# A change to a kernel

A Trainium2 kernel in raw Bass. Each change is traced through the code before it is run; then its result is given, and at the end why.

## The inputs

The reference program's inputs, by name, type and shape:

~~~text
x: float32 [8, 1024, 64]
adj: float32 [1024, 1024]
L0_gnn_H: float32 [1024, 64]
L0_gnn_W: float32 [64, 64]
L0_gnn_W_ind: float32 [64, 64]
L0_gnn_a_node: float32 [64]
L0_gnn_a_gn: float32 [64]
L0_gnn_a_ge: float32 [64]
L0_gnn_fcW: float32 [64, 128]
L0_gnn_fcb: float32 [128]
L0_gnn_av: float32 [128]
L1_gnn_node_embeddings: float32 [1024, 16]
L1_gnn_Wq: float32 [64, 64]
L1_gnn_bq: float32 [64]
L1_gnn_Wk: float32 [64, 64]
L1_gnn_bk: float32 [64]
L1_gnn_Wv: float32 [64, 64]
L2_gnn_embedding: float32 [1024, 16]
L2_gnn_weight: float32 [16, 3, 64, 64]
L2_gnn_bias: float32 [16, 64]
L3_gnn_net_params: float32 [8192]
~~~

## The kernel

This version passes the check below. Parts that the changes do not touch are left out, as marked.

~~~python
from contextlib import ExitStack
import concourse.bass as bass
from concourse import mybir
F32 = mybir.dt.float32
F32R = mybir.dt.float32r
BF16 = mybir.dt.bfloat16
I32 = mybir.dt.int32
ALU = mybir.AluOpType
ACT = mybir.ActivationFunctionType
AX = mybir.AxisListType
P = 128
B = 8
N = 1024
F = 64
E = 64
NT = N // P
BP = B // 2
BF = B * F
HALF = N // 2
# ... lines 20 to 25 left out
C_ID = 0
# ... lines 27 to 40 left out
W_FCB = W_FC + 2 * P
# ... lines 42 to 51 left out
def program(nc, x_nat, x_tr, adj_tr, h_nat, h_tr, consts, weights, w01, w2, emb_bias, out):
    ctx = ExitStack()
    with ctx:
        def sb(name, shape, dt=F32):
            return ctx.enter_context(nc.sbuf_tensor(name, shape, dt))
        stage_sems = []
        def sem(name):
            stage_sems.append(nc.alloc_semaphore(name))
            return stage_sems[-1]
# ... lines 61 to 64 left out
        PS = ctx.enter_context(nc.psum_tensor("PS", [P, 8, 512], F32))
        ADJH = sb("ADJH", [P, NT, N], F32R)
        ADJL = sb("ADJL", [P, NT, N], F32R)
        CN = sb("CN", [P, CW])
        WT = sb("WT", [P, WW])
        SLOT = NT * BF
# ... lines 71 to 83 left out
        ident = CN[:, C_ID:C_ID + P]
# ... lines 85 to 87 left out
        def wt(at, n, rows=P):
            return WT[0:rows, at:at + n]
        def tile(t):
            return slice(t * P, (t + 1) * P)
# ... lines 92 to 111 left out
        def norm_scales(dve, n, at=0):
# ... lines 113 to 121 left out
            dve.tensor_scalar(v, v, 1.0 / F, EPS, ALU.mult, ALU.add).then_inc(ln_var, 1)
# ... lines 123 to 192 left out
        consts_in, weights_in, xT_in, x_in, hT_in, hN_in, one_ready = (
            sem(s) for s in ("consts_in", "weights_in", "xT_in", "x_in", "hT_in", "hN_in", "one_ready"))
        adj_in = [sem(f"adj_in{i}") for i in range(4)]
        adjh_ready, adjl_ready, rest_seen, rest_ready, xwh_ready = (
            sem(s) for s in ("adjh_ready", "adjl_ready", "rest_seen", "rest_ready", "xwh_ready"))
        h_ready, h_out, xw_ready, xw_out = sem("h_ready"), sem("h_out"), sem("xw_ready"), sem("xw_out")
        hT_ready, hT_outA, hT_outD = sem("hT_ready"), sem("hT_outA"), sem("hT_outD")
        mask_ready, degB_ready, eff_ready, rank_ready = sem("mask_ready"), sem("degB_ready"), sem("eff_ready"), sem("rank_ready")
        rank_done = sem("rank_done")
        s_ready, s_copied, s_out, ex_max, ex_done = sem("s_ready"), sem("s_copied"), sem("s_out"), sem("ex_max"), sem("ex_done")
        hg_ready, hg_out = sem("hg_ready"), sem("hg_out")
        ind_ready, ind_scale, ind_out = sem("ind_ready"), sem("ind_scale"), sem("ind_out")
        et_ready, et_outA, et_outD = sem("et_ready"), sem("et_outA"), sem("et_outD")
        rz_ready, agg_ready, agg_out, aex_done, he_ready = (
            sem(s) for s in ("rz_ready", "agg_ready", "agg_out", "aex_done", "he_ready"))
        heT_ready, heT_out, fce_ready, the_done, se_ready, sm_ready, seB_ready, seB_out = (
            sem(s) for s in ("heT_ready", "heT_out", "fce_ready", "the_done", "se_ready", "sm_ready", "seB_ready", "seB_out"))
        zero_set, dstep, degT_ready, kq_ready, first_ready, sl = (
            sem(s) for s in ("zero_set", "dstep", "degT_ready", "kq_ready", "first_ready", "sl"))
        dn = [0]
        with nc.Block() as block:
# ... lines 214 to 234 left out
            def _(act):
# ... lines 236 to 243 left out
                for t in range(NT):
                    act.wait_ge(h_ready, t + 1)
                    act.activation(HP[:, t, :], PS[:, (2 * t) % 4, :], ACT.Copy, bias=1.0).then_inc(h_out, 1)
                    act.wait_ge(xw_ready, t + 1)
                    act.activation(XWH[:, t, :], PS[:, (2 * t + 1) % 4, :], ACT.Copy).then_inc(xwh_ready, 1)
                for q in range(BP):
                    act.wait_ge(hT_ready, 2 * q + 1)
                    act.activation(HT[:, q, 0:HALF], PS[:, 4 + (2 * q) % 4, :], ACT.Copy).then_inc(hT_outA, 1)
                    split_adj(q)
                for q in range(BP):
# ... lines 254 to 258 left out
                    if q >= 1:
                        act.wait_ge(ex_max, q)
                        act.activation(EX[:, q - 1, :], EX[:, q - 1, :], ACT.Exp, bias=nmx[:, q - 1:q],
                                       accum_out=Zs[:, q - 1:q]).then_inc(ex_done, 1)
                    split_adj(4 + q)
                act.wait_ge(ex_max, BP)
                act.activation(EX[:, 3, :], EX[:, 3, :], ACT.Exp, bias=nmx[:, 3:4],
                               accum_out=Zs[:, 3:4]).then_inc(ex_done, 1)
# ... lines 267 to 287 left out
                act.activation(AEX[:, :, :], AG[:, :, :], ACT.Exp, bias=CN[:, C_M1:C_M1 + 1]).then_inc(aex_done, 1)
# ... lines 289 to 295 left out
                for par in range(2):
                    act.activation(THE[:, par:BP:2, :], PS[:, 6 + par, 0:2 * P].rearrange("p (a c) -> p a c", c=P), ACT.Tanh,
                                   bias=wt(W_FCB, 1)).then_inc(the_done, 1)
# ... lines 299 to 304 left out
            def _(dve):
# ... lines 306 to 315 left out
                dve.tensor_scalar(limT, maskT, BIG, NEG, ALU.mult, ALU.add).then_inc(mask_ready, 1)
# ... lines 317 to 321 left out
                for q in range(BP):
                    dve.wait_ge(hT_ready, 2 * q + 2)
                    dve.tensor_copy(HT[:, q, HALF:N], PS[:, 4 + (2 * q + 1) % 4, :]).then_inc(hT_outD, 1)
# ... lines 325 to 329 left out
                for q in range(BP):
# ... lines 331 to 338 left out
                    dve.tensor_reduce(nmx[:, q:q + 1], EX[:, q, :], AX.X, ALU.max, negate=True).then_inc(ex_max, 1)
# ... lines 340 to 354 left out
                dve.scalar_tensor_tensor(degE[:, :], none[:, :], float(E), degH[:, :], ALU.mult, ALU.add).then_inc(degT_ready, 1)
# ... lines 356 to 360 left out
                dve.tensor_reduce(rest_max[:, NT:NT + 1], rest_max[:, 0:NT], AX.X, ALU.max).then_inc(rest_ready, 1)
# ... lines 362 to 375 left out
                dve.tensor_reduce(kq[:, :], kst[:, :], AX.X, ALU.add).then_inc(kq_ready, 1)
# ... lines 377 to 410 left out
            def _(pe):
# ... lines 412 to 421 left out
                for q in range(BP):
                    for half in range(2):
# ... lines 424 to 426 left out
                        pe.matmul(PS[:, 4 + u % 4, :], wt(W_H, P), XT[:, q, half * HALF:(half + 1) * HALF],
# ... lines 428 to 431 left out
                for half in range(2):
                    ins = pe.matmul(PS[:, half, :], CN[0:64, C_ONE:C_ONE + P], maskT[0:64, half * HALF:(half + 1) * HALF],
# ... lines 434 to 437 left out
                def node_scores(q):
                    for half in range(2):
# ... lines 440 to 442 left out
                        pe.matmul(PS[:, 4 + u % 4, :], wt(W_AN, P), HT[:, q, half * HALF:(half + 1) * HALF],
# ... lines 444 to 448 left out
                for half in range(2):
                    ins = pe.matmul(PS[:, 2 + half, :], CN[0:64, C_UP:C_UP + P], effT[0:64, half * HALF:(half + 1) * HALF],
                                    start=True, stop=True)
                ins.then_inc(rank_ready, 1)
                for t in range(NT):
                    for q in range(BP):
                        ins = pe.matmul(PS[:, 0, t * B + 2 * q:t * B + 2 * q + 2], HT[:, q, tile(t)], wt(W_GN, 2),
# ... lines 456 to 463 left out
                def industry(t):
# ... lines 465 to 471 left out
                    for m in range(NT):
                        pe.matmul(deg, ADJH[:, m, tile(t)], ONR[:, :], start=(m == 0), stop=False, skip_group_check=True)
                    with pe.If(rest > 0):
                        for m in range(NT):
                            pe.matmul(deg, ADJL[:, m, tile(t)], ONR[:, :], start=False, stop=False, skip_group_check=True)
# ... lines 477 to 479 left out
                for q in range(BP):
# ... lines 481 to 484 left out
                    for t in range(NT):
                        ins = pe.transpose(PS[:, 4 + 2 * (q % 2) + t // 4, (t % 4) * P:(t % 4 + 1) * P],
                                           EX[:, q, tile(t)], ident)
# ... lines 488 to 496 left out
                pe.transpose(PS[0:NT, 5, 0:P], degE[:, :], ident).then_inc(kq_ready, 1)
# ... lines 498 to 503 left out
                for a in range(2):
                    ins = pe.transpose(PS[:, 5, tile(a)], HE[:, 2 * a:2 * a + 2, :].rearrange("p a f -> p (a f)"), ident)
# ... lines 506 to 508 left out
                for q in range(BP):
                    ins = pe.matmul(PS[:, 6 + q % 2, tile(q // 2)], wt(W_FC + (q % 2) * P, P), HET[:, q // 2, :], start=True, stop=True)
                ins.then_inc(fce_ready, 1)
                pe.wait_ge(the_done, 2)
                for q in range(BP):
                    ins = pe.matmul(PS[:, 5, q:q + 1], THE[:, q, :], wt(W_AV, 1), start=True, stop=True)
# ... lines 515 to 536 left out
        sel_ready, small_ready, gath_ready, ts_ready, lg_ready, th_ready, xc_ready, be_ready, cc_ready = (
            sem(s) for s in ("sel_ready", "small_ready", "gath_ready", "ts_ready", "lg_ready", "th_ready",
                             "xc_ready", "be_ready", "cc_ready"))
        d_ready, m_ready, z_ready, e_ready, t_ready, wp_ready, wd_ready, zd_ready, acc_done, g_done, zq_step, z_init, agh_ready, agl_ready = (
            sem(s) for s in ("d_ready", "m_ready", "z_ready", "e_ready", "t_ready", "wp_ready", "wd_ready",
# ... lines 542 to 544 left out
        with nc.Block() as block:
# ... lines 546 to 551 left out
            def _(pe):
# ... lines 553 to 558 left out
                def gather(s):
                    pe.matmul(PS[:, s, :], SEL[:, s, :], AGH[:, :], start=True, stop=False, skip_group_check=True)
                    pe.matmul(PS[:, s, :], SEL[:, s, :], AGL[:, :], start=False, stop=True,
                              skip_group_check=True).then_inc(gath_ready, 1)
# ... lines 563 to 566 left out
                for t in range(NT):
# ... lines 568 to 570 left out
                    pe.matmul(acc, zero16[:, 0:P], zero16[:, :], start=True, stop=False, skip_group_check=True)
                    with pe.Fori(first[t], first[t + 1]) as j:
                        for s in range(PE_MIXED):
                            pe.wait_ge(m_ready, SLOTS * j + (s + 1))
                            pe.matmul(PS[:, s, :], ident, S0[:, s, :], start=False, stop=True,
                                      skip_group_check=True).then_inc(z_ready, 1)
                        pe.wait_ge(ts_ready, j + 1)
                        small(j + 1)
                        for s in range(SLOTS):
# ... lines 580 to 583 left out
                            pe.matmul(acc, ident, S0[:, s, :], start=False, stop=True,
                                      skip_group_check=True).then_inc(acc_done, 1)
                            gather(s)
            @block.vector
            def _(dve):
# ... lines 589 to 593 left out
                def small(j, tile_at):
                    dve.wait_ge(small_ready, j + 1)
                    dve.tensor_tensor(TS[:, :, :], PS[:, 4, 0:SLOTS * 17].rearrange("p (s c) -> p s c", c=17),
                                      HM[:, bass.ds(tile_at, 1), :].broadcast_to([P, SLOTS, 17]), ALU.add).then_inc(ts_ready, 1)
# ... lines 598 to 605 left out
                for t in range(NT):
# ... lines 607 to 610 left out
                    with dve.Fori(first[t], first[t + 1]) as j:
# ... lines 612 to 624 left out
                        def mixed(s):
                            dve.wait_ge(m_ready, SLOTS * j + (s + 1))
                            dve.tensor_tensor(S0[:, s, :], S0[:, s, :], PS[:, s, :], ALU.add).then_inc(zd_ready, 1)
# ... lines 628 to 638 left out
                        dve.tensor_reduce(ZQ[:, :], CC[:, :, :].rearrange("p s b -> p b s"), AX.X, ALU.add).then_inc(zq_step, 1)
                        elu(1)
                        dve.wait_ge(zq_step, 2 * j + 1)
                        dve.tensor_tensor(ZN[:, t % 2, :], ZN[:, t % 2, :], ZQ[:, :], ALU.add).then_inc(zq_step, 1)
# ... lines 643 to 652 left out
            def _(act):
                first = first_turns(act)
                act.activation(AGH[:, :], AGBD[:, :, :].rearrange("p b f -> p (b f)"), ACT.Copy).then_inc(agh_ready, 1)
                def small(j):
# ... lines 657 to 659 left out
                    act.activation(XC[:, :, :], LG[:, :, :], ACT.Exp).then_inc(xc_ready, 1)
                    act.wait_ge(th_ready, j + 1)
                    act.activation(BE[:, :, :], TH[:, :, :], ACT.Copy, scale=0.5, bias=0.5).then_inc(be_ready, 1)
                small(0)
                for t in range(NT):
                    with act.Fori(first[t], first[t + 1]) as j:
                        for s in range(SLOTS):
                            if s < PE_MIXED:
                                act.wait_ge(z_ready, PE_MIXED * j + (s + 1))
                            else:
                                act.wait_ge(zd_ready, (SLOTS - PE_MIXED) * j + (s - PE_MIXED + 1))
                            act.activation(S1[:, s, :], (PS if s < PE_MIXED else S0)[:, s, :], ACT.Exp,
                                           bias=CN[:, C_M1:C_M1 + 1]).then_inc(e_ready, 1)
# ... lines 673 to 675 left out
                    for b in range(B):
                        c = slice(b * F, (b + 1) * F)
                        ins = act.activation(GN[:, t, c], PS[:, 5 + t % 2, c], ACT.Copy, bias=-1.0, scale=ZN[:, t % 2, b:b + 1])
# ... lines 679 to 699 left out
        X1 = node_major(3)
# ... lines 701 to 703 left out
        th_diff, gT_r, iT_r, gT_o, iT_o, fc_ready, tn_done, av_done, kap_ready, gx_ready, kap_scaled, ig_scaled, ig_ready = (
            sem(s) for s in ("th_diff", "gT_r", "iT_r", "gT_o", "iT_o", "fc_ready", "tn_done", "av_done", "kap_ready",
                             "gx_ready", "kap_scaled", "ig_scaled", "ig_ready"))
        xr_ready, x1_centredP, x1_centredD, x1_doneP, x1_doneD = (
            sem(s) for s in ("xr_ready", "x1_centredP", "x1_centredD", "x1_doneP", "x1_doneD"))
        def x1_norm(engine, q, half):
            c = slice(4 * half, 4 * half + 4)
            return norm_apply(engine, X1[:, c, tile(q)], 2 * NT * q + 8 * half, 4, 2)
        with nc.Block() as block:
            @block.vector
            def _(dve):
# ... lines 715 to 720 left out
                for q in range(BP):
                    if q + 1 < BP:
                        difference(2 * q + 2)
                    x = X1[:, :, tile(q)]
                    dve.wait_ge(kap_ready, q + 1)
                    dve.tensor_scalar(KP[:, q, :, :], KP[:, q, :, :], 0.5, 0.5, ALU.mult, ALU.add).then_inc(kap_scaled, 1)
# ... lines 727 to 732 left out
                    dve.tensor_tensor(x, x, GN[:, :, tile(q)], ALU.add).then_inc(xr_ready, 1)
                    dve.wait_ge(xr_ready, q + 1)
                    first = 2 * NT * q
                    norm_stats(dve, lambda i: X1[:, (i - first) // 2, (2 * q + i % 2) * F:(2 * q + i % 2 + 1) * F],
# ... lines 737 to 746 left out
            def _(pool):
# ... lines 748 to 754 left out
                for q in range(BP):
                    pool.wait_ge(iT_r, q + 1)
                    pool.tensor_tensor(X1[:, :, tile(q)], IND[:, :, tile(q)], GN[:, :, tile(q)], ALU.subtract).then_inc(ig_ready, 1)
                    pool.wait_ge(gT_r, q + 1)
                    pool.wait_ge(ig_ready, q + 1)
                    pool.tensor_tensor(GN[:, :, tile(q)], GN[:, :, tile(q)], XN[:, :, tile(q)], ALU.add).then_inc(gx_ready, 1)
# ... lines 761 to 765 left out
            def _(act):
                def features_out(q):
                    for ready, dst, bank, done in ((gT_r, q % 2, 0, gT_o), (iT_r, 2 + q % 2, 2, iT_o)):
                        act.wait_ge(ready, q + 1)
                        if q >= 2:
                            act.wait_ge(fc_ready, 8 * (q - 1))
                        act.activation(FT[:, dst, :], PS[:, bank:bank + 2, :].rearrange("p a c -> p (a c)"), ACT.Copy).then_inc(done, 1)
# ... lines 773 to 777 left out
                for b in range(B):
                    if b >= 2:
                        act.wait_ge(av_done, b - 1)
                    for v in range(4 * b, 4 * b + 4):
                        act.wait_ge(fc_ready, v + 1)
                        half = v % 2
                        act.activation(TNH[:, (v // 2) % 4, half * HALF:(half + 1) * HALF], PS[:, 4 + v % HRING, :], ACT.Tanh,
                                       bias=wt(W_FCB, 1)).then_inc(tn_done, 1)
# ... lines 786 to 791 left out
            def _(pe):
                def turn(q):
                    if q >= 1:
                        pe.wait_ge(gT_o, q)
                    for t in range(NT):
                        ins = pe.transpose(PS[:, t // 4, (t % 4) * P:(t % 4 + 1) * P], GN[:, t, tile(q)], ident)
# ... lines 798 to 800 left out
                    for t in range(NT):
                        ins = pe.transpose(PS[:, 2 + t // 4, (t % 4) * P:(t % 4 + 1) * P], IND[:, t, tile(q)], ident)
                    ins.then_inc(iT_r, 1)
                def hidden(b):
                    q = b // 2
                    for v in range(4 * b, 4 * b + 4):
# ... lines 807 to 810 left out
                        pe.matmul(PS[:, 4 + v % HRING, :], wt(W_FC + (b % 2) * P, P),
                                  FT[:, (2 if w else 0) + q % 2, half * HALF:(half + 1) * HALF],
                                  start=True, stop=True).then_inc(fc_ready, 1)
                def score(b):
                    pe.wait_ge(th_diff, b + 1)
                    for t in range(NT):
                        at = b // 2 * 2 * NT + 2 * t + b % 2
                        ins = pe.matmul(PS[:, 7, at:at + 1], TNH[:, (2 * b + 1) % 4, tile(t)], wt(W_AV, 1), start=True, stop=True)
# ... lines 819 to 823 left out
                        turn(b // 2 + 1)
                    if b >= 1:
                        score(b - 1)
                score(B - 1)
        free_semaphores()
        X1T = feature_major(0)
        VH = rounded("VH", 5 * SLOT, [P, NT, BF])
        VL = rounded("VL", 6 * SLOT, [P, NT, BF])
        AV = node_major(1)
        KT = [arena[:, 4 * SLOT + i * N:4 * SLOT + (i + 1) * N] for i in range(2)]
        QT = [arena[:, 4 * SLOT + (2 + i) * N:4 * SLOT + (3 + i) * N] for i in range(2)]
        RING = 4
# ... lines 836 to 866 stand in the diff
                rest = pe.value_load(has_rest[0:1, 0:1], min_val=0, max_val=1)
                for t in range(NT):
                    if t >= 4:
                        pe.wait_ge(xT1_outD if t % 2 else xT1_outA, (t - 4) // 2 + 1)
                    for q in range(BP):
                        ins = pe.transpose(PS[:, t % 4, tile(q)], X1[:, t, tile(q)], ident)
                    ins.then_inc(xT1_ready, 1)
                pe.wait_ge(xT1_outA, 4)
                pe.wait_ge(xT1_outD, 4)
                for t in range(NT):
                    if t >= 2:
                        pe.wait_ge(v_out, t - 1)
                    for q in range(BP):
                        ins = pe.matmul(PS[:, 4 + t % 2, tile(q)], X1T[:, q, tile(t)], wt(W_V, P), start=True, stop=True)
                    ins.then_inc(v_ready, 1)
                for t in range(NT):
                    if t >= 2:
# ... lines 884 to 952 stand in the diff
                for t in range(0, NT, 2):
                    act.wait_ge(xT1_ready, t + 1)
                    act.activation(X1T[:, :, tile(t)], PS[:, t % 4, :].rearrange("p (q c) -> p q c", c=P), ACT.Copy).then_inc(xT1_outA, 1)
                for t in range(NT):
                    act.wait_ge(v_ready, t + 1)
                    act.activation(VH[:, t, :], PS[:, 4 + t % 2, :], ACT.Copy).then_inc(v_h, 1)
                for t in range(0, NT, 2):
# ... lines 960 to 974 stand in the diff
                projected("Q", 0, q_ready, QT, W_BQ, q_out)
                for i in range(PAIRS):
                    q, m = i // NT, i % NT
                    if m == LAG and q >= 1:
                        sums_out(q - 1)
                    if i >= RING:
# ... lines 981 to 988 stand in the diff
                        projected("Q", q + 1, q_ready, QT, W_BQ, q_out)
                sums_out(BP - 1)
            @block.gpsimd
            def _(pool):
                def scaled_values(i):
                    q, m = i // NT, i % NT
                    if i == 0:
                        pool.wait_ge(av1_outA, 4)
                        pool.wait_ge(av1_outD, 4)
                    pool.wait_ge(rz1_ready, i + 1)
                    if i >= RING:
                        pool.wait_ge(pv_done, i - RING + 1)
                    pool.tensor_tensor(AVN[:, i % RING, :, :], groups(AV[:, m, tile(q)]), spread(RZ[:, i, :]),
                                       ALU.mult).then_inc(avn_ready, 1)
                def apply_norm(q, k):
                    half, x = k % 2, X1[:, (k % 2) * 4:(k % 2) * 4 + 4, tile(q)]
# ... lines 1005 to 1014 left out
                for i in range(PAIRS):
# ... lines 1016 to 1019 left out
                for k in range(4):
                    apply_norm(BP - 2, k)
                apply_norm(BP - 1, 0)
                apply_norm(BP - 1, 2)
            @block.vector
            def _(dve):
                for t in range(1, NT, 2):
                    dve.wait_ge(xT1_ready, t + 1)
                    dve.tensor_copy(X1T[:, :, tile(t)], PS[:, t % 4, :].rearrange("p (q c) -> p q c", c=P)).then_inc(xT1_outD, 1)
                for t in range(NT):
                    dve.wait_ge(v_h, t + 1)
                    dve.tensor_tensor(VL[:, t, :], PS[:, 4 + t % 2, :], bits(VH[:, t, :]), ALU.subtract).then_inc(v_out, 1)
# ... lines 1032 to 1043 stand in the diff
                def norm_pair(q):
                    norm_scales(dve, 2 * NT, 2 * NT * q)
# ... lines 1046 to 1061 stand in the diff
                        if m == 0:
                            statistics(q - 2, 3)
# ... lines 1064 to 1072 stand in the diff
                dve.wait_ge(centredD, 1)
                dve.wait_ge(ln_rstd, 2 * BP)
                scale().then_inc(x2_doneD, 1)
        X2 = node_major(3)
        XA = node_major(4)
        XX = sb("XX", [P, B, 2, F])
        ZH = rounded("ZH", 5 * SLOT, [P, NT, BF])
        ZL = rounded("ZL", 6 * SLOT, [P, NT, BF])
        XG = node_major(1)
        X3 = node_major(0)
        W01F = arena[:, 0:D * F]
        W2F = arena[:, D * F:2 * D * F]
# ... lines 1085 to 1092 left out
        w_in, wh_ready, wl_ready, bo_ready, bo_out, init_done = (
            sem(s) for s in ("w_in", "wh_ready", "wl_ready", "bo_ready", "bo_out", "init_done"))
        z_h, z_l, a1_ready, a1_outA, a1_outD, a2_ready, a2_out = (
            sem(s) for s in ("z_h", "z_l", "a1_ready", "a1_outA", "a1_outD", "a2_ready", "a2_out"))
        kT_ready, k2_h, k2_l, gs_h, gs_l, gT_ready, g2_out, y_ready, acc_step, x3_done = (
            sem(s) for s in ("kT_ready", "k2_h", "k2_l", "gs_h", "gs_l", "gT_ready", "g2_out", "y_ready", "acc_step", "x3_done"))
        n_h, n_l, xx_ready, sy_ready, sy_added, x3_sum, x3_centred = (
            sem(s) for s in ("n_h", "n_l", "xx_ready", "sy_ready", "sy_added", "x3_sum", "x3_centred"))
# ... lines 1101 to 1109 left out
        def turn_round(t):
            return rounds.index((t, None))
        def product_round(t, j):
            return rounds.index((t, j))
        with nc.Block() as block:
# ... lines 1115 to 1120 left out
            def _(pool):
# ... lines 1122 to 1129 left out
                for t in range(NT):
                    pool.tensor_tensor(groups(X3[:, t, :]), groups(X2[:, t, :]),
                                       BO[:, t:t + 1, :].broadcast_to([P, B, F]), ALU.add).then_inc(init_done, 1)
# ... lines 1133 to 1144 left out
                for t in range(NT):
                    if t + 1 < NT:
                        low_parts(t + 1)
                    for j in range(4):
                        x = X3[:, t, (j // 2) * 4 * F:(j // 2 + 1) * 4 * F]
                        for d in range(DS):
# ... lines 1151 to 1154 left out
                            pool.tensor_tensor(x, x, SY[:, n % 4, :], ALU.add).then_inc(sy_added, 1)
# ... lines 1156 to 1220 left out
            def _(dve):
# ... lines 1222 to 1241 left out
                def statistics(t):
                    dve.wait_ge(acc_step, (DH - DS) * 4 * (t + 1))
                    dve.wait_ge(sy_added, DS * 4 * (t + 1))
                    dve.tensor_tensor(X3[:, t, :], X3[:, t, :], YD[t % 2], ALU.add).then_inc(x3_sum, 1)
                    dve.wait_ge(x3_sum, t + 1)
                    norm_stats(dve, lambda i: X3[:, t, (i - B * t) * F:(i - B * t + 1) * F], range(B * t, B * t + B))
# ... lines 1248 to 1254 left out
                for t in range(NT):
                    for j in range(4):
# ... lines 1257 to 1262 left out
                        for d in range(DH - DS):
# ... lines 1264 to 1267 left out
                            else:
                                dve.wait_ge(acc_step, steps)
                                ins = dve.scalar_tensor_tensor(acc, y, WT[:, e:e + 1], acc, ALU.mult, ALU.add)
                            ins.then_inc(acc_step, 1)
                            steps += 1
                        if t >= 1 and j == 0:
                            statistics(t - 1)
# ... lines 1275 to 1279 left out
                statistics(NT - 1)
# ... lines 1281 to 1284 left out
            def _(pe):
# ... lines 1286 to 1302 left out
                def banks_free(rnd):
                    if rnd < 2:
                        return
                    t, j = rounds[rnd - 2]
                    if j is None:
                        pe.wait_ge(k2_l, 2 * t + 2)
                        pe.wait_ge(g2_out, 2 * t + 2)
                    else:
                        pe.wait_ge(acc_step, (DH - DS) * (4 * t + j + 1))
                        pe.wait_ge(sy_ready, DS * (4 * t + j + 1))
                def turn(t):
                    at = 4 * (turn_round(t) % 2)
                    banks_free(turn_round(t))
                    pe.wait_ge(xx_ready, 2 * t + 2)
                    for b in range(B):
                        ins = pe.transpose(PS[:, at + b // 4, tile(b % 4)], XX[:, b, :, :].rearrange("p k f -> p (k f)"), ident)
                    ins.then_inc(kT_ready, 1)
                    pe.wait_ge(gs_l, t + 1)
                    for b in range(B):
                        ins = pe.transpose(PS[:, at + 2 + b // 4, tile(b % 4)], GS[:, t % 2, b, :, :].rearrange("p k f -> p (k f)"), ident)
                    ins.then_inc(gT_ready, 1)
                def products(t, j):
                    g, dh = j // 2, j % 2
                    at = 4 * (product_round(t, j) % 2)
                    banks_free(product_round(t, j))
                    pe.wait_ge(k2_l, 2 * t + g + 1)
                    pe.wait_ge(g2_out, 2 * t + g + 1)
                    c = slice(dh * DH * F, (dh + 1) * DH * F)
# ... lines 1331 to 1347 left out
        lt_ready, lt_out, z_r, z1_h, z1_l, z2_out, x4_centredP, x4_centredD, x4_doneP, x4_doneD, stored = (
            sem(s) for s in ("lt_ready", "lt_out", "z_r", "z1_h", "z1_l", "z2_out", "x4_centredP", "x4_centredD",
                             "x4_doneP", "x4_doneD", "stored"))
        NB = 2 * BP
        with nc.Block() as block:
# ... lines 1353 to 1360 left out
            def _(pe):
                rest = pe.value_load(has_rest[0:1, 0:1], min_val=0, max_val=1)
                def spread_nodes(u):
# ... lines 1364 to 1366 left out
                    for half in range(2):
                        c = slice(half * HALF, (half + 1) * HALF)
# ... lines 1369 to 1371 left out
                        for m in range(NT):
                            pe.matmul(acc, NH[:, m, tile(q)], ADJH[:, m, c], start=(m == 0), stop=False, skip_group_check=True)
                        with pe.If(rest > 0):
                            for m in range(NT):
                                pe.matmul(acc, NH[:, m, tile(q)], ADJL[:, m, c], start=False, stop=False, skip_group_check=True)
                        for m in range(NT):
                            ins = pe.matmul(acc, NL[:, m, tile(q)], ADJH[:, m, c], start=False, stop=(m == NT - 1), skip_group_check=True)
                        ins.then_inc(lt_ready, 1)
                def features(u):
# ... lines 1381 to 1384 left out
                    elif u >= BP + 2:
                        pe.wait_ge(z2_out, u - 1 - BP)
                    for t in range(NT):
                        ins = pe.matmul(PS[:, 4 + 2 * (u % 2) + t // 4, (t % 4) * P:(t % 4 + 1) * P], LT[:, u % 4, tile(t)],
                                        wt(W_L3 + layer * P, P), start=True, stop=True)
# ... lines 1390 to 1422 left out
            def _(dve):
# ... lines 1424 to 1427 left out
                for q in range(BP):
                    dve.wait_ge(z_r, BP + q + 1)
                    dve.scalar_tensor_tensor(X4[:, :, tile(q)], product(BP + q), 0.0, X3[:, :, tile(q)],
                                             ALU.max, ALU.add).then_inc(z2_out, 1)
# ... lines 1432 to 1501 left out
~~~

## The check

Each version is built for the chip and then run in the instruction-level simulator with its race detector on. The run must end, and the outputs must be finite and agree with the reference within bounds. A version can fail by a data race, a semaphore race, a deadlock, NaN or inf, wrong values, a read of memory that it has not written, or a refusal by the build. The simulator fills memory that was never written with NaN and refuses most reads of bytes that still belong to an earlier tile. The race detector takes semaphore waits and drains, with what follows from them, as order. Queue order serves between TensorE's matmuls and transposes, except in the row-tile case below; on another engine it does not order a compute instruction's write after an earlier compute instruction's read, whatever the distance. It also counts as data races, when nothing orders them, two engines on one PSUM bank and 32-partition quadrant, reads included; two matmuls from different row tiles of one tiling mode into one bank and quadrant; and two Pool instructions in which different Q7 cores both read or both write the same 16 partitions, the cores being counted from each operand's start partition. A wait on an engine's compute instruction covers its earlier compute instructions. Most reads of SBUF or PSUM bytes last written under another tensor's name are refused, padding included.

## Change 1, to the kernel above

~~~diff
--- before.py
+++ after.py
@@ -836,31 +836,39 @@
         EF = [arena[:, at * SLOT + j * N:at * SLOT + (j + 1) * N] for at in (2, 5) for j in range(4)]
         OT = [arena[:, 6 * SLOT + i * N:6 * SLOT + (i + 1) * N] for i in range(2)]
         PAIRS = BP * NT
+        NMH = sb("NMH", [P, RING, 2, 2])
         NMX = sb("NMX", [P, PAIRS, 2])
+        ZH2 = sb("ZH2", [P, RING, 2, 2])
         ZZ = sb("ZZ", [P, PAIRS, 2])
         RZ = sb("RZ", [P, PAIRS, 2])
         AVN = sb("AVN", [P, RING, 2, F])
         xT1_ready, xT1_outA, xT1_outD, v_ready, v_h, v_out, av1_ready, av1_outA, av1_outD = (
             sem(s) for s in ("xT1_ready", "xT1_outA", "xT1_outD", "v_ready", "v_h", "v_out", "av1_ready", "av1_outA", "av1_outD"))
-        k_ready, k_out, q_ready, q_out, s1_ready, max_ready, p_ready = (
-            sem(s) for s in ("k_ready", "k_out", "q_ready", "q_out", "s1_ready", "max_ready", "p_ready"))
+        k_ready, k_out, q_ready, q_out, s1_ready, half_max, max_ready, p_ready, z_ready = (
+            sem(s) for s in ("k_ready", "k_out", "q_ready", "q_out", "s1_ready", "half_max", "max_ready", "p_ready", "zz_ready"))
         rz1_ready, avn_ready, pv_done, o_copied, oT_ready, o_out, centred, centredD, x2_done, x2_doneD = (
             sem(s) for s in ("rz1_ready", "avn_ready", "pv_done", "o_copied", "oT_ready", "o_out",
                              "centred", "centredD", "x2_done", "x2_doneD"))
         LAG = 2
-        fills = [("K", 0), ("Q", 0)]
+        fills = [(kind, 0, half) for kind in "KQ" for half in range(2)]
+        frees = list(fills)
         for i in range(PAIRS):
-            fills += [("S", 2 * i), ("S", 2 * i + 1)]
-            if i % NT == 2 and i // NT + 1 < BP:
-                fills.append(("K", i // NT + 1))
-            if i % NT == 4 and i // NT + 1 < BP:
-                fills.append(("Q", i // NT + 1))
-            if i % NT == 3 and i // NT >= 1:
-                fills.append(("T", i // NT - 1))
-        fills.append(("T", BP - 1))
-        def banks(kind, i):
-            at = 2 * (fills.index((kind, i)) % 3)
-            return PS[:, at:at + 2, :]
+            q, m = i // NT, i % NT
+            fills += [("S", 2 * i + par, half) for half in range(2) for par in range(2)]
+            frees += [("S", 2 * i + par, half) for par in range(2) for half in range(2)]
+            if m in (2, 4) and q + 1 < BP:
+                fills += [("KQ"[m // 2 - 1], q + 1, half) for half in range(2)]
+                frees += [("KQ"[m // 2 - 1], q + 1, half) for half in range(2)]
+            if m == 3 and q >= 1:
+                fills += [("T", q - 1, half) for half in range(2)]
+                frees += [("T", q - 1, half) for half in range(2)]
+        fills += [("T", BP - 1, half) for half in range(2)]
+        IN_RING = 6
+        bank_of = {}
+        for k, unit in enumerate(fills):
+            bank_of[unit] = k if k < IN_RING else bank_of[frees[k - IN_RING]]
+        def bank(kind, i, half):
+            return PS[:, bank_of[(kind, i, half)], :]
         with nc.Block() as block:
             @block.tensor
             def _(pe):
@@ -884,69 +892,70 @@
                         pe.wait_ge(av1_outD if t % 2 else av1_outA, t // 2)
                     adjacent(pe, rest, t, PS[:, 6 + t % 2, :], lambda m: VH[:, m, :], lambda m: VL[:, m, :],
                              None if t else (v_h, v_out, 0)).then_inc(av1_ready, 1)
-                def banks_free(kind, i):
-                    at = fills.index((kind, i))
-                    if at >= 3:
-                        was, j = fills[at - 3]
-                        pe.wait_ge({"K": k_out, "Q": q_out, "S": p_ready, "T": o_out}[was], j + 1)
+                def bank_free(kind, i, half):
+                    at = fills.index((kind, i, half))
+                    if at >= IN_RING:
+                        was, j, part = frees[at - IN_RING]
+                        if was == "S":
+                            pe.wait_ge(p_ready, 2 * j + part + 1)
+                        else:
+                            pe.wait_ge({"K": k_out, "Q": q_out, "T": o_out}[was], 2 * j + part + 1)
                 def project(kind, q, at, ready):
-                    banks_free(kind, q)
                     for half in range(2):
-                        ins = pe.matmul(banks(kind, q)[:, half, :], wt(at, P), X1T[:, q, half * HALF:(half + 1) * HALF],
-                                        start=True, stop=True)
-                    ins.then_inc(ready, 1)
-                def scores(i):
+                        bank_free(kind, q, half)
+                        pe.matmul(bank(kind, q, half), wt(at, P), X1T[:, q, half * HALF:(half + 1) * HALF],
+                                  start=True, stop=True).then_inc(ready, 1)
+                def scores(i, half):
                     q, m = i // NT, i % NT
-                    if m == 0:
-                        pe.wait_ge(k_out, q + 1)
-                        pe.wait_ge(q_out, q + 1)
-                    for half in range(2):
-                        c = slice(half * HALF, (half + 1) * HALF)
-                        for par in range(2):
-                            if half == 0:
-                                banks_free("S", 2 * i + par)
-                            r = slice(64 * par, 64 * par + 64)
-                            ins = pe.matmul(banks("S", 2 * i + par)[:, half, :], KT[q % 2][r, tile(m)], QT[q % 2][r, c],
-                                            start=True, stop=True)
-                            if half == 1:
-                                ins.then_inc(s1_ready, 1)
-                def values(i):
+                    if m == 0 and half == 0:
+                        pe.wait_ge(k_out, 2 * q + 2)
+                        pe.wait_ge(q_out, 2 * q + 2)
+                    for par in range(2):
+                        bank_free("S", 2 * i + par, half)
+                    for par in range(2):
+                        r = slice(64 * par, 64 * par + 64)
+                        ins = pe.matmul(bank("S", 2 * i + par, half), KT[q % 2][r, tile(m)],
+                                        QT[q % 2][r, half * HALF:(half + 1) * HALF], start=True, stop=True)
+                        ins.then_inc(s1_ready, 1)
+                def values(i, half):
                     q, m = i // NT, i % NT
-                    pe.wait_ge(avn_ready, i + 1)
-                    if m == 0:
-                        if q >= 1:
-                            pe.wait_ge(o_copied, q)
-                        else:
+                    if half == 0:
+                        pe.wait_ge(avn_ready, i + 1)
+                        if i == 0:
                             pe.wait_ge(av1_outA, 4)
                             pe.wait_ge(av1_outD, 4)
+                        elif m == 0:
+                            pe.wait_ge(o_copied, q)
+                    for par in range(2):
+                        r = slice(64 * par, 64 * par + 64)
+                        ins = pe.matmul(PS[r, 6 + half, :], AVN[:, i % RING, par, :],
+                                        EF[2 * (i % RING) + par][:, half * HALF:(half + 1) * HALF],
+                                        start=(m == 0), stop=(m == NT - 1), skip_group_check=True)
+                    if half == 1:
+                        ins.then_inc(pv_done, 1)
+                def turn_back(q):
+                    pe.wait_ge(o_copied, q + 1)
                     for half in range(2):
-                        c = slice(half * HALF, (half + 1) * HALF)
-                        for par in range(2):
-                            r = slice(64 * par, 64 * par + 64)
-                            ins = pe.matmul(PS[r, 6 + half, :], AVN[:, i % RING, par, :], EF[2 * (i % RING) + par][:, c],
-                                            start=(m == 0), stop=(m == NT - 1), skip_group_check=True)
-                    ins.then_inc(pv_done, 1)
-                def turn_back(q):
-                    banks_free("T", q)
-                    pe.wait_ge(o_copied, q + 1)
-                    back = banks("T", q)
-                    for t in range(NT):
-                        ins = pe.transpose(back[:, t // 4, (t % 4) * P:(t % 4 + 1) * P], OT[q % 2][:, tile(t)], ident)
-                    ins.then_inc(oT_ready, 1)
+                        bank_free("T", q, half)
+                        for t in range(4):
+                            ins = pe.transpose(bank("T", q, half)[:, tile(t)], OT[q % 2][:, tile(4 * half + t)], ident)
+                        ins.then_inc(oT_ready, 1)
                 project("K", 0, W_K, k_ready)
                 project("Q", 0, W_Q, q_ready)
                 for i in range(PAIRS + LAG):
                     q, m = i // NT, i % NT
+                    for half in range(2):
+                        if i < PAIRS:
+                            scores(i, half)
+                        if i >= LAG:
+                            values(i - LAG, half)
                     if i < PAIRS:
-                        scores(i)
                         if m == 2 and q + 1 < BP:
                             project("K", q + 1, W_K, k_ready)
                         if m == 4 and q + 1 < BP:
                             project("Q", q + 1, W_Q, q_ready)
-                    if i >= LAG:
-                        values(i - LAG)
-                    if i < PAIRS and m == 3 and q >= 1:
-                        turn_back(q - 1)
+                        if m == 3 and q >= 1:
+                            turn_back(q - 1)
                 turn_back(BP - 1)
             @block.scalar
             def _(act):
@@ -960,15 +969,16 @@
                     act.wait_ge(av1_ready, t + 1)
                     act.activation(AV[:, t, :], PS[:, 6, :], ACT.Copy).then_inc(av1_outA, 1)
                 def projected(kind, q, ready, dst, at, done):
-                    act.wait_ge(ready, q + 1)
                     if q >= 2:
-                        act.wait_ge(s1_ready, 2 * NT * (q - 1))
-                    act.activation(dst[q % 2], banks(kind, q).rearrange("p a c -> p (a c)"), ACT.Identity,
-                                   bias=wt(at, 1)).then_inc(done, 1)
+                        act.wait_ge(s1_ready, 4 * NT * (q - 1))
+                    for half in range(2):
+                        act.wait_ge(ready, 2 * q + half + 1)
+                        act.activation(dst[q % 2][:, half * HALF:(half + 1) * HALF], bank(kind, q, half), ACT.Identity,
+                                       bias=wt(at, 1)).then_inc(done, 1)
                 def sums_out(q):
                     act.wait_ge(pv_done, NT * (q + 1))
                     if q >= 2:
-                        act.wait_ge(oT_ready, q - 1)
+                        act.wait_ge(oT_ready, 2 * (q - 1))
                     act.activation(OT[q % 2], PS[:, 6:8, :].rearrange("p a c -> p (a c)"), ACT.Copy).then_inc(o_copied, 1)
                 act.wait_ge(av1_ready, NT)
                 projected("K", 0, k_ready, KT, W_BK, k_out)
@@ -981,8 +991,10 @@
                         act.wait_ge(pv_done, i - RING + 1)
                     for par in range(2):
                         act.wait_ge(max_ready, 2 * i + par + 1)
-                        act.activation(EF[2 * (i % RING) + par], banks("S", 2 * i + par).rearrange("p a c -> p (a c)"), ACT.Exp,
-                                       bias=NMX[:, i, par:par + 1], accum_out=ZZ[:, i, par:par + 1]).then_inc(p_ready, 1)
+                        for half in range(2):
+                            act.activation(EF[2 * (i % RING) + par][:, half * HALF:(half + 1) * HALF], bank("S", 2 * i + par, half),
+                                           ACT.Exp, bias=NMX[:, i, par:par + 1],
+                                           accum_out=ZH2[:, i % RING, par, half:half + 1]).then_inc(p_ready, 1)
                     if m == 2 and q + 1 < BP:
                         projected("K", q + 1, k_ready, KT, W_BK, k_out)
                     if m == 4 and q + 1 < BP:
@@ -1032,12 +1044,13 @@
                 for t in range(1, NT, 2):
                     dve.wait_ge(av1_ready, t + 1)
                     dve.tensor_copy(AV[:, t, :], PS[:, 7, :]).then_inc(av1_outD, 1)
-                def residual(q):
-                    dve.wait_ge(oT_ready, q + 1)
-                    dve.scalar_tensor_tensor(X1[:, :, tile(q)], banks("T", q).rearrange("p a (t c) -> p (a t) c", c=P), 0.0,
-                                             X1[:, :, tile(q)], ALU.max, ALU.add).then_inc(o_out, 1)
+                def residual(q, half):
+                    dve.wait_ge(oT_ready, 2 * q + half + 1)
+                    x = X1[:, 4 * half:4 * half + 4, tile(q)]
+                    dve.scalar_tensor_tensor(x, bank("T", q, half).rearrange("p (t c) -> p t c", c=P), 0.0, x,
+                                             ALU.max, ALU.add).then_inc(o_out, 1)
                 def statistics(q, part):
-                    dve.wait_ge(o_out, q + 1)
+                    dve.wait_ge(o_out, 2 * q + part // 2 + 1)
                     first = 2 * NT * q
                     norm_stats(dve, lambda i: X1[:, (i - first) // 2, (2 * q + i % 2) * F:(2 * q + i % 2 + 1) * F],
                                range(first + 4 * part, first + 4 * part + 4))
@@ -1046,16 +1059,23 @@
                 for i in range(PAIRS + 1):
                     q, m = i // NT, i % NT
                     if i < PAIRS:
-                        for par in range(2):
-                            dve.wait_ge(s1_ready, 2 * i + par + 1)
-                            dve.tensor_reduce(NMX[:, i, par:par + 1], banks("S", 2 * i + par), AX.XY, ALU.max,
-                                              negate=True).then_inc(max_ready, 1)
+                        for half in range(2):
+                            for par in range(2):
+                                dve.wait_ge(s1_ready, 4 * i + 2 * half + par + 1)
+                                dve.tensor_reduce(NMH[:, i % RING, par, half:half + 1], bank("S", 2 * i + par, half), AX.X, ALU.max,
+                                                  negate=True).then_inc(half_max, 1)
+                                if half == 1:
+                                    dve.wait_ge(half_max, 4 * i + 3 + par)
+                                    dve.tensor_tensor(NMX[:, i, par:par + 1], NMH[:, i % RING, par, 0:1], NMH[:, i % RING, par, 1:2],
+                                                      ALU.min).then_inc(max_ready, 1)
                     if i >= 1:
-                        dve.wait_ge(p_ready, 2 * i)
+                        dve.wait_ge(p_ready, 4 * i)
+                        dve.tensor_tensor(ZZ[:, i - 1, :], ZH2[:, (i - 1) % RING, :, 0], ZH2[:, (i - 1) % RING, :, 1], ALU.add).then_inc(z_ready, 1)
+                        dve.wait_ge(z_ready, i)
                         dve.reciprocal(RZ[:, i - 1, :], ZZ[:, i - 1, :]).then_inc(rz1_ready, 1)
                     if i < PAIRS and q >= 1:
-                        if m == 4:
-                            residual(q - 1)
+                        if m in (4, 5):
+                            residual(q - 1, m - 4)
                         if m >= 5:
                             statistics(q - 1, m - 5)
                     if q >= 2:
@@ -1064,9 +1084,10 @@
                         if m == 1:
                             norm_pair(q - 2)
                 norm_pair(BP - 2)
-                residual(BP - 1)
-                for part in range(4):
-                    statistics(BP - 1, part)
+                for half in range(2):
+                    residual(BP - 1, half)
+                    statistics(BP - 1, 2 * half)
+                    statistics(BP - 1, 2 * half + 1)
                 norm_pair(BP - 1)
                 centre, scale = norm_apply(dve, X1[:, 4:8, tile(BP - 1)], 2 * NT * (BP - 1) + 8, 4, 2)
                 centre().then_inc(centredD, 1)
~~~

### Trace

1. The diff, hunk by hunk.
- Setup: adds `NMH`, `ZH2` (SBUF, `[P, RING, 2, 2]`) and semaphores `half_max`, `z_ready`. `fills` now lists half units, `frees` lists release order, and `bank_of` maps units to PSUM banks 0-5 (`IN_RING = 6`).
- PE: `bank_free`, `project`, `scores(i, half)`, `values(i, half)` and `turn_back` work by half; `k_ready`, `q_ready`, `s1_ready` and `oT_ready` count halves.
- ACT `projected` and `sums_out`: new counts on `s1_ready`, `oT_ready`, `k_out`, `q_out`.
- ACT exp: two activations per score, with `accum_out` into `ZH2`; `p_ready` counts halves.
- DVE `residual(q, half)` and `statistics`: `o_out` counts halves.
- DVE pair loop: two half maxima and a `min`; a `ZZ` add before the reciprocal; `residual` is split over m = 4 and m = 5.
- DVE tail: residuals and statistics interleaved by half.

2. Does the bank map give each bank to one live unit? Indices 0-3 are K0 and Q0, banks 0-3. Pair 0 takes 4-7: (S,0,0) bank 4, (S,1,0) bank 5, (S,0,1) takes `frees[0]` = K0 half 0, bank 0, and (S,1,1) takes bank 1. Pair 1 takes 8-11: `frees[2]` to `frees[5]` are Q0's two halves, (S,0,0), (S,0,1), giving banks 2, 3, 4, 0. `frees` permutes only inside a group of four, so every lookup at k-6 finds a mapped unit, and each unit passes its bank on at most once.

3. Do the release counts match? ACT increments `p_ready` with par outside and half inside, so score j half h is increment 2j+h+1, which is `2 * j + part + 1`. For j = 0 the halves give 1 and 2. The DVE maximum reads the same bank earlier, and ACT waits `max_ready` before its exp, so `p_ready` covers that read too. These waits are sound.

4. Are the maxima right? For pair i the `half_max` increments are 4i+1, 4i+2 (half 0), then 4i+3, 4i+4. The wait `4 * i + 3 + par` covers both halves of its own par. The values are negated maxima, so `ALU.min` yields the negated overall maximum. The operands are SBUF float32. The wait also satisfies the Trainium skill's VectorE warning that a same-engine read after write needs a semaphore.

5. Can `NMH` or `ZH2` be overwritten early? Both have four slots. At pair 4 the DVE rewrites `NMH` slot 0. Earlier, in iteration 1, it passed `dve.wait_ge(p_ready, 4)`, and those exps waited for `max_ready` 2, which follows the reads of slot 0. For `ZH2`, ACT at pair 4 waits `pv_done` 1, which follows `avn_ready` 1, `rz1_ready` 1 and so the `ZZ` add. `dve.wait_ge(p_ready, 4 * i)` puts all four sums of pair i-1 before their read. Both close.

6. Are KT and QT replaced too early? `projected` for q = 2 waits `s1_ready` at 4·8·1 = 32, all the scores of q = 0, which are the last users of buffer 0. `sums_out(2)` waits `oT_ready` 2, both halves of T0. Both counts agree.

7. Does the PE's order of issue agree with `fills`? In each trip it issues scores half 0, values half 0, scores half 1, values half 1, then K, Q or T. The indices run: pair 2 at 12-15 and K1 at 16-17; pair 3 at 18-21; pair 4 at 22-25 and Q1 at 26-27; pairs 5-9 at 28-47; pair 10 at 48-51 and K2 at 52-53; pair 11 at 54-57 and T0 at 58-59; pair 12 at 60-63 and Q2 at 64-65; pair 13 at 66-69. The orders agree.

8. Can the waits close a circle near an inserted unit? Q1 half 0 at 26 looks at `frees[20]`, (S,7,0), needing `p_ready` 15, from pair 3. Pair 3's exps need no later PE work. K2 half 0 at 52 looks at `frees[46]`, (S,19,0), from pair 9: no circle either. T0 half 0 at 58 looks at `frees[52]`, K2 half 0, released by ACT's `projected("K", 2, ...)` after pair 10's exps. That also proceeds.

9. What of Q2? Half 0 at 64 looks at `frees[58]`, T0 half 0, and waits `o_out` 1. Half 1 at 65 looks at `frees[59]`, T0 half 1, and waits `o_out` 2·0+1+1 = 2. The PE issues Q2 in trip i = 12 (q = 1, m = 4), before any score of pair 13.

10. Who raises `o_out` to 2? In DVE trip 12, after pair 12's maxima and the reciprocal of pair 11, `residual(q - 1, m - 4)` is `residual(0, 0)`, giving `o_out` 1. Q2 half 0 then runs. `residual(0, 1)` stands in trip 13, where m = 5. That trip begins with the maxima, whose first wait is `dve.wait_ge(s1_ready, 4 * i + 2 * half + par + 1)`: 4·13+1 = 53.

11. Can `s1_ready` be 53 by then? Pairs 0-12 give 4·13 = 52. The 53rd comes from `scores(13, 0)`, behind `project("Q", q + 1, W_Q, q_ready)` in the PE's program. The PE stands at `o_out` ≥ 2; the DVE stands at `s1_ready` ≥ 53 before the residual that would supply it. No other printed line increments `o_out`, and an engine runs its own waits in program order. ACT cannot help: after pair 12's exps it enters `projected("Q", 2, ...)`, takes half 0, and waits `q_ready` 6, which needs the blocked matmul. The circle closes regardless of timing.

12. Does the shift by one trip account for it? The removed code did the whole residual at m = 4, ahead of pair 13's maxima, so a Q release depending on T was met in the same trip. The new `if m in (4, 5)` moves half 1 past a wait on later PE work. The same pattern would recur for Q3 at pair 20. K is not affected, since its ring predecessors are scores.

13. Remaining places. `statistics(0, 0)` at m = 5 waits `o_out` 1, and parts 2 and 3 wait 2, after the half-1 residual in program order; these counts are consistent. The tail handles half 0 and its two parts, then half 1, also consistent. In `values`, the m = 0 wait on `o_copied` stands in half 0, before both output banks are restarted.

14. The steps before pair 12 show no race or wrong count in the printed lines. The certain fault is the circle in steps 9-11: PE at Q2 half 1, DVE at pair 13's first maximum, ACT at Q2 half 1. Forecast: the run stops in a deadlock during this attention block.

Verdict before the run: it deadlocks (chance of passing: 3 in 100).

### Result

The version deadlocked.

~~~text
DeadlockException: Deadlock detected!
simulate(): machine quiescent with 22 timeline(s) still parked — deadlock:
  core 0 I-4650: parked on SemWait { wait: SyncWait { sync_type: semaphore, id: 126, ant_name: Some("o_out"), wait_mode: sem_ge_imm, wait_value: Some(2), wait_reg: None }, receive_overhead_ns: 29 }
  core 0 I-5104: parked on SemWait { wait: SyncWait { sync_type: semaphore, id: 114, ant_name: Some("q_ready"), wait_mode: sem_ge_imm, wait_value: Some(6), wait_reg: None }, receive_overhead_ns: 8 }
  core 0 I-5293: parked on SemWait { wait: SyncWait { sync_type: semaphore, id: 121, ant_name: Some("rz1_ready"), wait_mode: sem_ge_imm, wait_value: Some(13), wait_reg: None }, receive_overhead_ns: 8 }
  core 0 I-5636: parked on SemWait { wait: SyncWait { sync_type: semaphore, id: 116, ant_name: Some("s1_ready"), wait_mode: sem_ge_imm, wait_value: Some(53), wait_reg: None }, receive_overhead_ns: 7 }
[cut]
~~~

## Trying a fix

Steps 9 to 11 found it: I-4650 is the PE at `o_out` 2, I-5104 ACT at `q_ready` 6, I-5636 the DVE at `s1_ready` 53. Pair 29 would repeat it: its half 0 inherits both T2 banks. Both residual halves belong in trip m = 4. The message is cut.

~~~diff
--- before.py
+++ after.py
@@ -1075,6 +1075,7 @@
                         dve.reciprocal(RZ[:, i - 1, :], ZZ[:, i - 1, :]).then_inc(rz1_ready, 1)
                     if i < PAIRS and q >= 1:
-                        if m in (4, 5):
-                            residual(q - 1, m - 4)
+                        if m == 4:
+                            for half in range(2):
+                                residual(q - 1, half)
                         if m >= 5:
                             statistics(q - 1, m - 5)
~~~

In trip 12 the DVE raises `o_out` to 2 before waiting for pair 13; both transposes were issued in trip 11, so Q2 proceeds. Trip 20 likewise gives `o_out` 4 for Q3, and trip 28 gives 6 before pair 29 needs T2's banks. The `statistics` counts still follow their residuals. The half-sized reads and writes and all counts stay as they were. The remaining risk is a race later in the block, or a count in left-out lines, that the deadlock hid. Chance of passing: 90 in 100.

The patched version passed the check.

The pass confirms that Q2, Q3 and the scores of pair 29 now get their banks; no run tested the circle at pair 29 alone, and the patched version was not run on a chip. The patch cures the fault. It gives up only the spread of the residual over m = 4 and 5. The forecast's "both transposes" are two groups of four, one group per half.

## Why change 1 failed

The deciding rule comes from the code: each engine meets its waits in program order, and a wait must not need, directly or through other engines' waits, an increment that stands behind it. Before the change, the whole residual ran at m = 4, ahead of the next pair's maxima. The Trainium skill's page on hangs lists an unsatisfiable set of semaphore waits as a usual cause, so a chip would hang too (not run).

The trace in hindsight. The forecast before the run was right, and by the true cause: steps 9 to 11 decided it and hold. The result settles that nothing failed earlier in this run. Step 12's recurrence at pair 20 was never reached; by the code Q3 would wait for `o_out` 4 in the same way (not run). The trace did not name the like circle at pair 29. Step 11 looked only at printed lines for other `o_out` increments; the message confirms that none came. The pass of the patched version shows no second fault behind the first.

To carry over. When the units of a ring of buffers or the place of a consumer change, find the unit that inherits each buffer and check that the releasing instruction does not stand behind a wait that needs, directly or through other engines, work issued after the wait for that buffer.
